# A change to a kernel

A Trainium2 kernel in raw Bass for eight cores. Each change is traced through the code before it is run; then its result is given, and at the end why.

## The inputs

From the reference program:

~~~python
kernel_name = 'mk_seq_preln_d1_jaxref_2048_c44570'
def setup_inputs(seed: int = 0):
    np.random.seed(seed)
    _w = jnp.asarray
    def _L0_attn_setup():
        import jax, jax.numpy as jnp
        import numpy as np
        B, T, D_MODEL = (4, 2048, 2048)
        NUM_HEADS, HEAD_SIZE = (16, 128)
        MODEL_SIZE = 2048
        key = jax.random.key(seed)
        ks = jax.random.split(key, 9)
        s = 0.02 / np.sqrt(D_MODEL)
        so = 0.02 / np.sqrt(NUM_HEADS * HEAD_SIZE)
        return {'query': jax.random.normal(ks[0], (B, T, D_MODEL), jnp.float32), 'w_q': jax.random.normal(ks[1], (D_MODEL, NUM_HEADS * HEAD_SIZE), jnp.float32) * s, 'b_q': jnp.zeros((NUM_HEADS * HEAD_SIZE,), jnp.float32), 'w_k': jax.random.normal(ks[2], (D_MODEL, NUM_HEADS * HEAD_SIZE), jnp.float32) * s, 'b_k': jnp.zeros((NUM_HEADS * HEAD_SIZE,), jnp.float32), 'w_v': jax.random.normal(ks[3], (D_MODEL, NUM_HEADS * HEAD_SIZE), jnp.float32) * s, 'b_v': jnp.zeros((NUM_HEADS * HEAD_SIZE,), jnp.float32), 'w_o': jax.random.normal(ks[4], (NUM_HEADS * HEAD_SIZE, MODEL_SIZE), jnp.float32) * so, 'b_o': jnp.zeros((MODEL_SIZE,), jnp.float32)}
    _L0_attn_in = _L0_attn_setup()
    def _L0_ffn_setup():
        import jax, jax.numpy as jnp
        import numpy as np
        B, S, D, H = (4, 2048, 2048, 8192)
        def fwht(x):
            orig_shape = x.shape
            n = orig_shape[-1]
            x = x.reshape(-1, n)
            h = 1
            while h < n:
                xb = x.reshape(-1, n // (2 * h), 2, h)
                a = xb[:, :, 0, :]
                b = xb[:, :, 1, :]
                x = jnp.stack([a + b, a - b], axis=2).reshape(-1, n)
                h *= 2
            scale = jnp.asarray(1.0 / np.sqrt(n), dtype=x.dtype)
            return (x * scale).reshape(orig_shape)
        key = jax.random.key(seed)
        kx, k1, k2, k3 = jax.random.split(key, 4)
        x = jax.random.normal(kx, (B, S, D), dtype=jnp.float32)
        W1 = jax.random.normal(k1, (H, D), dtype=jnp.float32) * (1.0 / np.sqrt(D))
        W2 = jax.random.normal(k2, (D, H), dtype=jnp.float32) * (1.0 / np.sqrt(H))
        W3 = jax.random.normal(k3, (H, D), dtype=jnp.float32) * (1.0 / np.sqrt(D))
        return {'x': x, 'W1': W1, 'W2': W2, 'W3': W3}
    _L0_ffn_in = _L0_ffn_setup()
    _d = {
        "L0_attn_query": _L0_attn_in["query"],
        "L0_attn_w_q": _L0_attn_in["w_q"],
        "L0_attn_b_q": _L0_attn_in["b_q"],
        "L0_attn_w_k": _L0_attn_in["w_k"],
        "L0_attn_b_k": _L0_attn_in["b_k"],
        "L0_attn_w_v": _L0_attn_in["w_v"],
        "L0_attn_b_v": _L0_attn_in["b_v"],
        "L0_attn_w_o": _L0_attn_in["w_o"],
        "L0_attn_b_o": _L0_attn_in["b_o"],
        "L0_ffn_W1": _L0_ffn_in["W1"],
        "L0_ffn_W2": _L0_ffn_in["W2"],
        "L0_ffn_W3": _L0_ffn_in["W3"],
    }
    _x0 = _d["L0_attn_query"]
    _d["L0_attn_query"] = jax.random.normal(jax.random.fold_in(jax.random.key(seed), 1), (4, 2048, 2048), dtype=_x0.dtype)
    del _x0
    return _d
~~~

## The kernel

This version passes the check below. Parts that the changes do not touch are left out, as marked.

~~~python
import contextlib
import numpy as np
import ml_dtypes
import concourse.bass as bass
import concourse.mybir as mybir
from concourse.bass_utils import run_bass_kernel_spmd
F32 = mybir.dt.float32
BF16 = mybir.dt.bfloat16
AF = mybir.ActivationFunctionType
ALU = mybir.AluOpType
D = 2048
T = 2048
TQ = 1024
NH = 16
HD = 128
HF = 8192
NDC = D // 128
NTC = T // 128
NQC = TQ // 128
NHB = HF // 128
NG = 8
SCALE = float(1.0 / np.sqrt(HD))
FW_SCALE = float(1.0 / np.sqrt(HF))
EPS = 1e-5
KB = 1024
AR_BYTES = 207 * KB
SPLIT = 60
LAG = 12
def key_cols(s):
    return 256 * (s + 1)
def fills(u):
    s = u % 8
    first = (u // 8) * 20 + (2 * s if s < 4 else 8 + 3 * (s - 4))
    return list(range(first, first + (2 if s < 4 else 3)))
def butterfly_order():
    def ready(base, size):
        if size == 1:
            return []
        h = size // 2
        return ready(base, h) + ready(base + h, h) + [(i, h, base + size - 1) for i in range(base, base + h)]
    body = [p for p in ready(0, 32) + ready(32, 32) if p[2] < SPLIT]
    late = [p[:2] for p in ready(32, 32) if p[2] >= SPLIT]
    steps, at = [], 0
    for n in range(2 * SPLIT + 2):
        now = []
        while at < len(body) and len(now) < 4 and body[at][2] <= (n - 3) // 2:
            now.append(body[at])
            at += 1
        steps.append(now)
    assert at == len(body), at
    return steps, late, [(i, 32) for i in range(32)]
def butterfly_places(pairs):
    place = list(range(NHB))
    free = NHB
    moves = []
    for i, dist in pairs:
        a, b = place[i], place[i + dist]
        moves.append((a, b, free))
        place[i], place[i + dist], free = free, a, b
    return moves, place
def ffn_sequence():
    return ([(hb, qb) for hb in range(SPLIT) for qb in range(2)] +
            [(hb, qb) for qb in range(2) for hb in range(SPLIT, NHB)])
def down_sequence():
    out = [(0, c) for c in range(LAG)]
    for c in range(LAG, 64):
        out += [(0, c), (1, c - LAG)]
    return out + [(1, c) for c in range(64 - LAG, 64)]
def build_nc():
    nc = bass.Bass("TRN2", target_bir_lowering=False)
    x_h = nc.dram_tensor("x", [T, D], F32, kind="ExternalInput").ap()
    wq_h = nc.dram_tensor("wq", [NG * 128, NDC * 256], F32, kind="ExternalInput").ap()
    wk_h = nc.dram_tensor("wk", [NG * 128, NDC * 256], F32, kind="ExternalInput").ap()
    wv_h = nc.dram_tensor("wv", [NG * 128, NDC * 256], F32, kind="ExternalInput").ap()
    wo_h = nc.dram_tensor("wo", [4 * 128, 16 * 512], F32, kind="ExternalInput").ap()
    bqkv_h = nc.dram_tensor("bqkv", [128, 48], F32, kind="ExternalInput").ap()
    bob_h = nc.dram_tensor("bob", [128, D], F32, kind="ExternalInput").ap()
    w13_h = nc.dram_tensor("w13", [NHB * 128, 2 * D], F32, kind="ExternalInput").ap()
    w2_h = nc.dram_tensor("w2", [64 * 128, 4 * 512], F32, kind="ExternalInput").ap()
    mask_h = nc.dram_tensor("maskt", [128, 256], F32, kind="ExternalInput").ap()
    h128_h = nc.dram_tensor("h128", [128, 128], BF16, kind="ExternalInput").ap()
    idb_h = nc.dram_tensor("identb", [128, 128], BF16, kind="ExternalInput").ap()
    out_h = nc.dram_tensor("out", [TQ, D], F32, kind="ExternalOutput").ap()
    x1_hbm = nc.dram_tensor("x1_spill", [TQ, D], F32, kind="Internal").ap()
    x_own = x_h.rearrange("(t w p) n -> p t w n", w=2, p=128)
    steps, late, top = butterfly_order()
    body_pairs = [p[:2] for now in steps for p in now]
    moves, place = butterfly_places(body_pairs + late + top)
    n_body = len(body_pairs)
    n_late = len(late)
    ffn_seq = ffn_sequence()
# ... lines 92 to 94 left out
    def top_done(half, i):
        if half == 0:
            return 2 * (n_body + n_late + 2 * i + 1)
        return 2 * (n_body + 2 * n_late + 32 + i + 1)
    es = contextlib.ExitStack()
    with es:
        arena = es.enter_context(nc.sbuf_tensor("arena", [128, AR_BYTES], mybir.dt.uint8))[:, :]
        psum = es.enter_context(nc.psum_tensor("pfd", [128, 4096], F32))[:, :]
        psum_bf = psum.bitcast(BF16)
        pair = [psum[:, i * 1024:(i + 1) * 1024] for i in range(4)]
        def view(off, dtype, elems):
            size = 4 if dtype == F32 else 2
            assert off + elems * size <= AR_BYTES, (off, elems)
            return arena[:, off:off + elems * size].bitcast(dtype)
        def pf(bank):
            return psum[:, bank * 512:(bank + 1) * 512]
        def pbf(bank):
            return psum_bf[:, bank * 1024:(bank + 1) * 1024]
        identb = view(0, BF16, 128)
# ... lines 114 to 121 left out
        bn6 = view(1024, F32, NQC * 4 * 6)
# ... lines 123 to 127 left out
        mv = view(2304, F32, NQC * 2)
        sd2 = view(2368, F32, NQC)
        rs2 = view(2432, F32, NQC)
        kT_g = [view(192 * KB, BF16, 2 * T), view(4 * KB, BF16, 2 * T)]
        qT_g = [view((12 + 4 * i) * KB, BF16, 2 * TQ) for i in range(2)]
        v_g = [view((20 + 8 * i) * KB, BF16, NTC * 256) for i in range(2)]
        pr = [view((36 + 4 * i) * KB, BF16, T) for i in range(3)]
        ptT = [view(48 * KB, BF16, 8 * 512), view(56 * KB, BF16, 16 * 512)]
        ptT3 = [ptT[i].rearrange("p (c q) -> p c q", q=512) for i in range(2)]
        xlnT = view(72 * KB, BF16, NDC * T)
        xlnT3 = xlnT.rearrange("p (c t) -> p c t", c=NDC)
        xlnT5 = xlnT.rearrange("p (c s w t) -> p c s w t", c=NDC, w=2, t=128)
        attnT = view(136 * KB, BF16, NDC * TQ)
        wk_s = view(168 * KB, BF16, NDC * 256)
        wq_s = view(176 * KB, BF16, NDC * 256)
        wv_s = view(184 * KB, BF16, NDC * 256)
        mask_sb = view(200 * KB, F32, 256)
        xrow = [view(at * KB, F32, D) for at in (136, 144, 152, 160, 56, 64, 4)]
        n_x = len(xrow)
        xln = pr
        bob_s = view(192 * KB, F32, D)
        x1 = view(72 * KB, F32, NQC * D)
        x1_3 = x1.rearrange("p (t n) -> p t n", t=NQC)
        wo_sv = [view((168 + 16 * i) * KB, BF16, 16 * 512) for i in range(2)]
        xln2 = [view(68 * KB, BF16, D), view(202 * KB, BF16, D)]
        xln2T = [view((4 + 16 * i) * KB, BF16, NDC * 512) for i in range(2)]
        xln2T3 = [v.rearrange("p (c t) -> p c t", c=NDC) for v in xln2T]
        w13_s = [view((36 + 8 * i) * KB, BF16, 2 * D) for i in range(4)]
        silu_sb = [view((68 + i) * KB, BF16, 512) for i in range(2)]
        slot_at = [136 + 2 * i for i in range(32)] + [72 + 2 * i for i in range(32)] + [200]
        hid = [view(at * KB, BF16, TQ) for at in slot_at]
        ring_at = [202, 4, 8, 12, 16, 36, 40, 44, 48, 52, 56, 20, 24, 28, 32]
        ring_free = [0, 124, 124, 124, 124, 125, 125, 126, 126, 127, 127, 128, 128, 128, 128]
        ring = [view(at * KB, BF16, 4 * 512) for at in ring_at]
        out_sb = [view((60 + 2 * i) * KB, F32, 512) for i in range(4)]
        n_ring = len(ring)
        def sem(name):
            return es.enter_context(nc.semaphore(name))
        d_ident, d_const = sem("d_ident"), sem("d_const")
        d_x = [sem(f"d_x{i}") for i in range(n_x)]
        d_wq, d_wk, d_wv = sem("d_wq"), sem("d_wk"), sem("d_wv")
        d_wo = [sem(f"d_wo{i}") for i in range(2)]
        d_pt = [sem(f"d_pt{i}") for i in range(4)]
        d_bob, d_x1out = sem("d_bob"), sem("d_x1out")
        d_xres = [sem(f"d_xres{i}") for i in range(4)]
        d_w13 = [sem(f"d_w13_{i}") for i in range(4)]
        d_w2 = [sem(f"d_w2_{i}") for i in range(n_ring)]
        d_x1in = [sem(f"d_x1in{i}") for i in range(4)]
        d_out = [sem(f"d_out{i}") for i in range(4)]
        p_ln1, p_kq, p_v, p_qk = sem("p_ln1"), sem("p_kq"), sem("p_v"), sem("p_qk")
        p_av, p_o, p_ln2 = sem("p_av"), sem("p_o"), sem("p_ln2")
        p_gl, p_h, p_down, p_w2free = sem("p_gl"), sem("p_h"), sem("p_down"), sem("p_w2free")
        a_sd1, a_ap1, a_ev1 = sem("a_sd1"), sem("a_ap1"), sem("a_ev1")
        a_kq, a_exp = sem("a_kq"), sem("a_exp")
        a_sd2, a_ev2, a_silu, a_h = sem("a_sd2"), sem("a_ev2"), sem("a_silu"), sem("a_h")
        v_set, v_bn1, v_mv1, v_rs1, v_nb1, v_ap1 = (sem("v_set"), sem("v_bn1"), sem("v_mv1"), sem("v_rs1"),
                                                    sem("v_nb1"), sem("v_ap1"))
        v_v, v_mask, v_max, v_rl, v_scale = sem("v_v"), sem("v_mask"), sem("v_max"), sem("v_rl"), sem("v_scale")
        v_attn = sem("v_attn")
        v_x1, v_bn, v_mv, v_rs2, v_ap2 = sem("v_x1"), sem("v_bn"), sem("v_mv"), sem("v_rs2"), sem("v_ap2")
        v_hid, v_bf, v_out = sem("v_hid"), sem("v_bf"), sem("v_out")
        g_xb = sem("g_xb")
        block = es.enter_context(nc.Block())
        @block.sync
        def _(e):
            def load_x(tc):
                e.dma_start(out=xrow[tc % n_x][:, :],
                            in_=x_h[tc * 128:(tc + 1) * 128, :]).then_inc(d_x[tc % n_x], 16)
# ... lines 196 to 198 left out
                e.wait_ge(v_ap1, tc - n_x + 1)
                e.wait_ge(a_ap1, tc - n_x + 1)
                load_x(tc)
            for U in range(8 * NH):
                s, head = U % 8, U // 8
                grp = s // 4
                if U == 16 * (NG - 1) + 8:
                    e.dma_start(out=bob_s[:, :], in_=bob_h[:, :]).then_inc(d_bob, 16)
                e.wait_ge(v_scale, U + 1)
                if head > 0 and s % 4 == 0:
                    e.wait_ge(p_av, 2 * head - 1 + grp)
                e.dma_start_transpose(out=ptT3[grp][:, 0:2 * s + 2, (s % 4) * 128:(s % 4 + 1) * 128],
                                      in_=pr[U % 3][:, 0:key_cols(s)]).then_inc(d_pt[U % 4], 16)
            for t in range(NQC):
                e.wait_ge(v_x1, 24 + t + 1)
                e.dma_start(out=x1_hbm[t * 128:(t + 1) * 128, :],
                            in_=x1[:, t * D:(t + 1) * D]).then_inc(d_x1out, 16)
            e.wait_ge(d_x1out, 16 * NQC)
            e.wait_ge(p_gl, n_ffn)
            for g in range(8):
                db, half = g // 2, g % 2
                cols = slice(db * 512, (db + 1) * 512)
                for q in range(4):
                    t = half * 4 + q
# ... lines 223 to 234 left out
        def _(e):
            for g in range(NG):
# ... lines 237 to 241 left out
                if g == 1:
                    e.wait_ge(p_kq, 10)
                elif g > 1:
                    e.wait_ge(p_kq, 12 * (g - 1) + 8)
                e.dma_start(out=wk_s[:, :], in_=wk_h[rows, :]).then_inc(d_wk, 16)
# ... lines 247 to 250 left out
                e.dma_start(out=wq_s[:, :], in_=wq_h[rows, :]).then_inc(d_wq, 16)
                if g > 0:
                    e.wait_ge(p_v, 16 * g)
                    e.dma_start(out=wv_s[:, :], in_=wv_h[rows, :]).then_inc(d_wv, 16)
            e.wait_ge(p_kq, 12 * NG)
            e.dma_start(out=wo_sv[0][:, :], in_=wo_h[0:128, :]).then_inc(d_wo[0], 16)
            e.wait_ge(p_v, 16 * NG)
            for db in range(4):
                e.dma_start(out=x1_3[:, :, db * 512:(db + 1) * 512],
                            in_=x_own[:, :, 0, db * 512:(db + 1) * 512]).then_inc(d_xres[db], 16)
            e.wait_ge(d_bob, 16)
            for db in range(4):
                e.wait_ge(d_xres[db], 16)
                for t in range(NQC):
                    part = x1[:, t * D + db * 512:t * D + (db + 1) * 512]
                    e.tensor_tensor(out=part, in0=part, in1=bob_s[:, db * 512:(db + 1) * 512],
                                    op=ALU.add).then_inc(g_xb, 1)
            e.wait_ge(p_v, 16 * NG)
            e.wait_ge(g_xb, 32)
            e.dma_start(out=wo_sv[1][:, :], in_=wo_h[128:256, :]).then_inc(d_wo[1], 16)
            for db in range(2, 4):
                e.wait_ge(p_o, 8 * (db - 1))
                e.dma_start(out=wo_sv[db - 2][:, :],
                            in_=wo_h[db * 128:(db + 1) * 128, :]).then_inc(d_wo[db - 2], 16)
            e.wait_ge(p_av, 2 * NH)
            for hb in range(NHB):
                if hb >= 4:
                    e.wait_ge(p_gl, 2 * (hb - 4) + 2)
                e.dma_start(out=w13_s[hb % 4][:, :],
                            in_=w13_h[hb * 128:(hb + 1) * 128, :]).then_inc(d_w13[hb % 4], 16)
            for c in range(64):
                r = c % n_ring
                if c == 0:
                    e.wait_ge(p_ln2, NQC)
                elif c < n_ring:
                    e.wait_ge(p_gl, ring_free[r])
                elif (c - n_ring) % 16 == 15:
                    e.wait_ge(p_down, 8 * ((c - n_ring) // 16) + 8)
                else:
                    e.wait_ge(p_w2free, c - n_ring + 1 - (c - n_ring) // 16)
                e.dma_start(out=ring[r][:, :], in_=w2_h[c * 128:(c + 1) * 128, :]).then_inc(d_w2[r], 16)
        @block.tensor
        def _(e):
            def kq_part(it, n, is_k, i, dcs):
                if dcs[0] == 0:
# ... lines 296 to 298 left out
                    elif it >= 2:
                        e.wait_ge(v_v, 16 * it - 1 + n)
                    if is_k and i == 0:
                        e.wait_ge(d_wk, 16 * (it + 1))
# ... lines 303 to 315 left out
                if dcs[-1] == NDC - 1:
                    ins.then_inc(p_kq, 1)
            def v_group(it, tc, bank):
                if tc == 0:
                    e.wait_ge(d_wv, 16 * (it + 1))
                for dc in range(NDC):
                    ins = e.matmul(pf(bank)[:, 0:256], xlnT3[:, dc, tc * 128:(tc + 1) * 128],
                                   wv_s[:, dc * 256:(dc + 1) * 256],
                                   start=(dc == 0), stop=(dc == NDC - 1))
                ins.then_inc(p_v, 1)
            e.wait_ge(d_ident, 16)
            n = 0
            for j in range(NTC + 1):
                if j < NTC:
# ... lines 330 to 333 left out
                    for dc in range(NDC):
                        ins = e.transpose(pbf(2 * (j % 2) + dc // 8)[:, (dc % 8) * 128:(dc % 8 + 1) * 128],
                                          xln[j % 3][:, dc * 128:(dc + 1) * 128], identb[:, :])
                    ins.then_inc(p_ln1, 1)
                if j >= 1:
                    e.wait_ge(a_ev1, 2 * j)
                    if j >= 3:
                        e.wait_ge(v_v, j - 2)
                    v_group(0, j - 1, 6 + (j - 1) % 2)
                if j >= 1 and j % 4 == 0:
# ... lines 344 to 346 left out
                if j >= 1 and j % 8 == 0:
                    for hh in range(2):
                        kq_part(0, n, False, 2 * (j // 8 - 1) + hh, range(NDC))
                        n += 1
            def fill(it, f):
                if f < 24:
                    n, part = f // 2, f % 2
                    kq_part(it, n, n < 8, n if n < 8 else n - 8, range(8 * part, 8 * part + 8))
                else:
                    tc = f - 24
                    if tc < 2:
                        e.wait_ge(a_kq, 12 * it + 11 + tc)
                    else:
                        e.wait_ge(v_v, 16 * it + tc - 1)
                    v_group(it, tc, 4 + tc % 2)
            def logits(U):
                s, head = U % 8, U // 8
                g, hh = head // 2, head % 2
                if U % 16 == 0:
                    e.wait_ge(a_kq, 12 * (g + 1))
                if s == 0 or s >= 4:
                    if U > 0:
                        e.wait_ge(a_exp, U)
                elif U > 1:
                    e.wait_ge(a_exp, U - 1)
                base = 1024 * (s % 2) if s < 4 else 0
                for lo in range(0, key_cols(s), 512):
                    hi = min(lo + 512, key_cols(s))
                    ins = e.matmul(psum[:, base + lo:base + hi],
                                   qT_g[g % 2][:, hh * TQ + s * 128:hh * TQ + (s + 1) * 128],
                                   kT_g[g % 2][:, hh * T + lo:hh * T + hi], start=True, stop=True)
                ins.then_inc(p_qk, 1)
            def weighted_values(head, grp):
                g, hh = head // 2, head % 2
                for k in range(4):
                    e.wait_ge(d_pt[k], 16 * (2 * head + grp + 1))
                e.wait_ge(v_v, 16 * (g + 1))
                if 2 * head + grp > 0:
                    e.wait_ge(v_attn, 2 * head + grp)
                last = 8 * grp + 7
                for c in range(last + 1):
                    lo = 128 * max(0, c // 2 - 4 * grp)
                    ins = e.matmul(pf(7)[:, lo:512],
                                   v_g[g % 2][:, c * 256 + hh * 128:c * 256 + (hh + 1) * 128],
                                   ptT[grp][:, c * 512 + lo:(c + 1) * 512],
                                   start=(c == 0), stop=(c == last))
                ins.then_inc(p_av, 1)
            for U in range(8 * NH):
                s, it = U % 8, U // 16 + 1
                units = fills(U % 16) if it < NG else []
                logits(U)
                for f in units[0:2]:
                    fill(it, f)
                if s == 6:
                    weighted_values(U // 8, 0)
                if U > 2 and s == 2:
                    weighted_values(U // 8 - 1, 1)
                for f in units[2:]:
                    fill(it, f)
            weighted_values(NH - 1, 1)
            e.wait_ge(v_attn, 2 * NH)
            def ln2_transposes(t):
                e.wait_ge(v_ap2, t + 1)
                if t >= 2:
                    e.wait_ge(a_ev2, 2 * (t - 1))
                for dc in range(NDC):
                    ins = e.transpose(pbf(4 + 2 * (t % 2) + dc // 8)[:, (dc % 8) * 128:(dc % 8 + 1) * 128],
                                      xln2[t % 2][:, dc * 128:(dc + 1) * 128], identb[:, :])
                ins.then_inc(p_ln2, 1)
            for db in range(4):
                e.wait_ge(d_wo[db % 2], 16 * (db // 2 + 1))
                for t in range(NQC):
                    n = db * 8 + t
                    if n >= 4:
                        e.wait_ge(v_x1, n - 3)
                    for hc in range(16):
                        ins = e.matmul(pf(n % 4), attnT[:, hc * TQ + t * 128:hc * TQ + (t + 1) * 128],
                                       wo_sv[db % 2][:, hc * 512:(hc + 1) * 512],
                                       start=(hc == 0), stop=(hc == 15))
                    ins.then_inc(p_o, 1)
                    if db == 3 and t >= 2:
                        ln2_transposes(t - 2)
            def hadamard(k, slot, lo, hi):
                if k >= 2:
                    e.wait_ge(a_h, k - 1)
                for h in range(lo, hi):
                    ins = e.matmul(pf(4 + 2 * (k % 2) + h - lo), h128_s[:, :],
                                   hid[slot][:, h * 512:(h + 1) * 512], start=True, stop=True)
                ins.then_inc(p_h, 1)
            e.wait_ge(v_x1, 32)
            for n, (hb, qb) in enumerate(ffn_seq):
                if qb == 0:
                    e.wait_ge(d_w13[hb % 4], 16 * (hb // 4 + 1))
# ... lines 440 to 446 left out
                for dc in range(NDC):
# ... lines 448 to 450 left out
                    ins = e.matmul(pf(2 * (n % 2) + 1), w[:, D + dc * 128:D + (dc + 1) * 128], rhs,
                                   start=(dc == 0), stop=(dc == NDC - 1))
                ins.then_inc(p_gl, 1)
                if n == 0:
                    ln2_transposes(6)
# ... lines 456 to 467 left out
            for half, c in down_seq:
# ... lines 469 to 472 left out
                if db == 0:
                    e.wait_ge(v_bf, top_done(half, 2 * part + 1))
                if half == 1 and c == 0:
                    e.wait_ge(a_h, 2 * NHB - SPLIT)
                for q in range(4):
# ... lines 478 to 484 left out
                    if part == 15:
                        ins.then_inc(p_down, 1)
                if half == 1 and part < 15:
                    ins.then_inc(p_w2free, 1)
        @block.scalar
        def _(e):
            def kq_evict(it, n, is_k, i):
                b, hh = i // 2, i % 2
                head = 2 * it + hh
                e.wait_ge(p_kq, 12 * it + n + 1)
                if it >= 2 and n == 0:
                    e.wait_ge(p_qk, 16 * (it - 1))
                if is_k:
                    e.activation(out=kT_g[it % 2][:, hh * T + b * 512:hh * T + (b + 1) * 512], in_=pf(4 + n % 2),
                                 func=AF.Identity, bias=bk_s[:, head:head + 1]).then_inc(a_kq, 1)
                else:
                    e.activation(out=qT_g[it % 2][:, hh * TQ + b * 512:hh * TQ + (b + 1) * 512], in_=pf(4 + n % 2),
                                 func=AF.Identity, bias=bqs_s[:, head:head + 1], scale=SCALE).then_inc(a_kq, 1)
# ... lines 503 to 537 left out
            def fill_evict(it, f):
                if f < 24 and f % 2 == 1:
                    n = f // 2
                    kq_evict(it, n, n < 8, n if n < 8 else n - 8)
            for U in range(8 * NH):
# ... lines 543 to 550 left out
                e.activation(out=pr[U % 3][:, 0:key_cols(s)], in_=psum[:, base:base + key_cols(s)], func=AF.Exp,
                             bias=nmax[:, U % 4:U % 4 + 1], accum_out=lsum[:, U % 4:U % 4 + 1]).then_inc(a_exp, 1)
                for f in units[1:]:
                    fill_evict(it, f)
            def ln2_evict(t):
                e.wait_ge(p_ln2, t + 1)
                if t == 0:
                    e.wait_ge(g_xb, 32)
                for part in range(2):
                    e.activation(out=xln2T3[t // 4][:, part * 8:(part + 1) * 8, (t % 4) * 128:(t % 4 + 1) * 128],
                                 in_=pbf(4 + 2 * (t % 2) + part).rearrange("p (c t) -> p c t", c=8),
                                 func=AF.Copy).then_inc(a_ev2, 1)
            for t in range(NQC):
                e.wait_ge(v_mv, t + 1)
                e.activation(out=sd2[:, t:t + 1], in_=mv[:, 2 * t + 1:2 * t + 2],
                             func=AF.Sqrt, bias=eps_col[:, :]).then_inc(a_sd2, 1)
                if t >= 2:
                    ln2_evict(t - 2)
            def hadamard_evict(k, slot, lo, hi):
                e.wait_ge(p_h, k + 1)
                e.activation(out=hid[slot][:, lo * 512:hi * 512],
                             in_=pair[2 + k % 2][:, 0:(hi - lo) * 512],
                             func=AF.Identity, scale=FW_SCALE).then_inc(a_h, 1)
            for n, (hb, qb) in enumerate(ffn_seq):
# ... lines 575 to 577 left out
                if n == 0:
                    e.wait_ge(p_ln2, NQC - 1)
                e.activation(out=silu_sb[n % 2][:, :], in_=pf(2 * (n % 2)), func=AF.Silu).then_inc(a_silu, 1)
                if n == 0:
                    ln2_evict(6)
# ... lines 583 to 591 left out
        def _(e):
            e.memset(eps_col[:, :], EPS).then_inc(v_set, 1)
            for i in range(NTC + 4):
                if i < NTC:
                    e.wait_ge(d_x[i % n_x], 16 * (i // n_x + 1))
                    for q in range(4):
                        at = (i % 2) * 24 + q * 6
                        e.bn_stats(bn1[:, at:at + 6], xrow[i % n_x][:, q * 512:(q + 1) * 512]).then_inc(v_bn1, 1)
                    e.wait_ge(v_bn1, 4 * i + 4)
                    e.bn_aggr(mv1[:, 2 * i:2 * i + 2], bn1[:, (i % 2) * 24:(i % 2 + 1) * 24]).then_inc(v_mv1, 1)
                if 1 <= i <= NTC:
                    t = i - 1
# ... lines 604 to 617 left out
                if i >= 4:
                    t = i - 4
                    e.wait_ge(p_v, t + 1)
                    e.tensor_copy(v_g[0][:, t * 256:(t + 1) * 256], pf(6 + t % 2)[:, 0:256]).then_inc(v_v, 1)
            def v_evict(it, f):
                if f >= 24:
                    tc = f - 24
                    e.wait_ge(p_v, 16 * it + tc + 1)
                    if tc == 0 and it >= 2:
                        e.wait_ge(p_av, 4 * (it - 1))
                    e.tensor_copy(v_g[it % 2][:, tc * 256:(tc + 1) * 256], pf(4 + tc % 2)[:, 0:256]).then_inc(v_v, 1)
            def attention_out(head, grp):
                e.wait_ge(p_av, 2 * head + grp + 1)
                e.tensor_scalar(out=attnT[:, head * TQ + grp * 512:head * TQ + (grp + 1) * 512], in0=pf(7),
                                scalar1=bv_s[:, head:head + 1], scalar2=None, op0=ALU.add).then_inc(v_attn, 1)
            for U in range(8 * NH):
                s, it = U % 8, U // 16 + 1
                units = fills(U % 16) if it < NG else []
                col = slice(U % 4, U % 4 + 1)
                base = 1024 * (s % 2) if s < 4 else 0
                last = psum[:, base + key_cols(s) - 256:base + key_cols(s)]
                e.wait_ge(p_qk, U + 1)
                e.tensor_tensor(out=last, in0=last, in1=mask_sb[:, :], op=ALU.add).then_inc(v_mask, 1)
                e.wait_ge(v_mask, U + 1)
                e.tensor_reduce(nmax[:, col], psum[:, base:base + key_cols(s)], axis=mybir.AxisListType.X,
                                op=ALU.max, negate=True).then_inc(v_max, 1)
                for f in units[0:2]:
                    v_evict(it, f)
                e.wait_ge(a_exp, U + 1)
                e.reciprocal(rl[:, col], lsum[:, col]).then_inc(v_rl, 1)
                e.wait_ge(v_rl, U + 1)
                probs = pr[U % 3][:, 0:key_cols(s)]
                e.tensor_scalar(out=probs, in0=probs, scalar1=rl[:, col], scalar2=None,
                                op0=ALU.mult).then_inc(v_scale, 1)
                if s == 6:
                    attention_out(U // 8, 0)
                if U > 2 and s == 2:
                    attention_out(U // 8 - 1, 1)
                for f in units[2:]:
                    v_evict(it, f)
            attention_out(NH - 1, 1)
            def ln2_apply(t):
                e.wait_ge(a_sd2, t + 1)
                e.reciprocal(rs2[:, t:t + 1], sd2[:, t:t + 1]).then_inc(v_rs2, 1)
                if t >= 2:
                    e.wait_ge(p_ln2, t - 1)
                e.wait_ge(v_rs2, t + 1)
                e.tensor_scalar(out=xln2[t % 2][:, :], in0=x1[:, t * D:(t + 1) * D],
                                scalar1=mv[:, 2 * t:2 * t + 1], scalar2=rs2[:, t:t + 1],
                                op0=ALU.subtract, op1=ALU.mult).then_inc(v_ap2, 1)
            for db in range(4):
                for t in range(NQC):
                    n = db * 8 + t
                    part = x1[:, t * D + db * 512:t * D + (db + 1) * 512]
                    e.wait_ge(p_o, n + 1)
                    e.wait_ge(g_xb, n + 1)
                    e.tensor_tensor(out=part, in0=part, in1=pf(n % 4), op=ALU.add).then_inc(v_x1, 1)
                    e.wait_ge(v_x1, n + 1)
                    e.bn_stats(bn6[:, (t * 4 + db) * 6:(t * 4 + db + 1) * 6], part).then_inc(v_bn, 1)
                    if db == 3:
                        e.wait_ge(v_bn, n + 1)
                        e.bn_aggr(mv[:, 2 * t:2 * t + 2], bn6[:, t * 24:(t + 1) * 24]).then_inc(v_mv, 1)
                        if t >= 1:
                            ln2_apply(t - 1)
            ln2_apply(7)
            def product(n):
                hb, qb = ffn_seq[n]
                e.wait_ge(a_silu, n + 1)
                if n == 0:
                    e.wait_ge(d_x1out, 16 * NQC)
                e.tensor_tensor(out=hid[hb][:, qb * 512:(qb + 1) * 512], in0=silu_sb[n % 2][:, :],
                                in1=pf(2 * (n % 2) + 1), op=ALU.mult).then_inc(v_hid, 1)
            def butterfly(move, done, lo, hi):
                a, b, f = moves[move]
                if done > 0:
                    e.wait_ge(v_bf, 2 * done)
                e.tensor_tensor(out=hid[f][:, lo:hi], in0=hid[a][:, lo:hi], in1=hid[b][:, lo:hi],
                                op=ALU.add).then_inc(v_bf, 1)
                e.tensor_tensor(out=hid[a][:, lo:hi], in0=hid[a][:, lo:hi], in1=hid[b][:, lo:hi],
                                op=ALU.subtract).then_inc(v_bf, 1)
# ... lines 698 to 727 left out
            for g in range(8):
                half = g % 2
                for q in range(4):
                    e.wait_ge(p_down, 4 * g + q + 1)
                    e.wait_ge(d_x1in[q], 16 * (g + 1))
                    e.tensor_tensor(out=out_sb[q][:, :], in0=out_sb[q][:, :], in1=pf(4 * half + q),
                                    op=ALU.add).then_inc(v_out, 1)
    return nc
_NC_CACHE = None
def _get_nc():
    global _NC_CACHE
    if _NC_CACHE is None:
        _NC_CACHE = build_nc()
    return _NC_CACHE
def _hadamard(n):
    h = np.array([[1.0]], dtype=np.float32)
    while h.shape[0] < n:
        h = np.block([[h, h], [h, -h]])
    return h.astype(np.float32)
# ... lines 747 to 785 left out
def kernel(**inputs):
    in_maps = prep_in_maps(**inputs)
    nc = _get_nc()
    res = run_bass_kernel_spmd(nc, in_maps, core_ids=list(range(8)))
    out = np.empty((4, T, D), dtype=np.float32)
    for c in range(8):
        b, half = c // 2, c % 2
        out[b].reshape(8, 2, 128, D)[:, half] = res.results[c]["out"].reshape(8, 128, D)
    return out
~~~

## The check

Each version is built for the chip and then run in the instruction-level simulator with its race detector on. The run must end, and the outputs must be finite and agree with the reference within bounds. A version can fail by a data race, a semaphore race, a deadlock, NaN or inf, wrong values, a read of memory that it has not written, or a refusal by the build. The simulator fills memory that was never written with NaN and refuses most reads of bytes that still belong to an earlier tile.

## Change 1, to the kernel above

~~~diff
--- before.py
+++ after.py
@@ -32,6 +32,15 @@
     s = u % 8
     first = (u // 8) * 20 + (2 * s if s < 4 else 8 + 3 * (s - 4))
     return list(range(first, first + (2 if s < 4 else 3)))
+def partial_units(u):
+    each = (0, 1, 2, 2, 2, 3, 3, 3)
+    first = 16 * (u // 8) + sum(each[:u % 8])
+    return list(range(first, first + each[u % 8]))
+def projection_order():
+    out = []
+    for t in range(NQC):
+        out += [(2, t), (0, t), (1, t)]
+    return out + [(3, t) for t in range(NQC)]
 def butterfly_order():
     def ready(base, size):
         if size == 1:
@@ -82,6 +91,8 @@
     idb_h = nc.dram_tensor("identb", [128, 128], BF16, kind="ExternalInput").ap()
     out_h = nc.dram_tensor("out", [TQ, D], F32, kind="ExternalOutput").ap()
     x1_hbm = nc.dram_tensor("x1_spill", [TQ, D], F32, kind="Internal").ap()
+    wo_tail_src = wo_h.rearrange("(d p) n -> p d n", p=128)
+    out_order = projection_order()
     x_own = x_h.rearrange("(t w p) n -> p t w n", w=2, p=128)
     steps, late, top = butterfly_order()
     body_pairs = [p[:2] for now in steps for p in now]
@@ -145,7 +156,8 @@
         xrow = [view(at * KB, F32, D) for at in (136, 144, 152, 160, 56, 64, 4)]
         n_x = len(xrow)
         xln = pr
-        bob_s = view(192 * KB, F32, D)
+        bob_s = [view(202 * KB, F32, 1024), view(20 * KB, F32, 1024)]
+        wo_tail = view(12 * KB, BF16, 2 * 2 * 512)
         x1 = view(72 * KB, F32, NQC * D)
         x1_3 = x1.rearrange("p (t n) -> p t n", t=NQC)
         wo_sv = [view((168 + 16 * i) * KB, BF16, 16 * 512) for i in range(2)]
@@ -168,13 +180,15 @@
         d_wq, d_wk, d_wv = sem("d_wq"), sem("d_wk"), sem("d_wv")
         d_wo = [sem(f"d_wo{i}") for i in range(2)]
         d_pt = [sem(f"d_pt{i}") for i in range(4)]
-        d_bob, d_x1out = sem("d_bob"), sem("d_x1out")
-        d_xres = [sem(f"d_xres{i}") for i in range(4)]
+        d_bob, d_x1out = [sem(f"d_bob{i}") for i in range(2)], sem("d_x1out")
+        d_wotail = sem("d_wotail")
+        d_xres = [sem(f"d_xres{i}") for i in range(8)]
         d_w13 = [sem(f"d_w13_{i}") for i in range(4)]
         d_w2 = [sem(f"d_w2_{i}") for i in range(n_ring)]
         d_x1in = [sem(f"d_x1in{i}") for i in range(4)]
         d_out = [sem(f"d_out{i}") for i in range(4)]
         p_ln1, p_kq, p_v, p_qk = sem("p_ln1"), sem("p_kq"), sem("p_v"), sem("p_qk")
+        p_part = sem("p_part")
         p_av, p_o, p_ln2 = sem("p_av"), sem("p_o"), sem("p_ln2")
         p_gl, p_h, p_down, p_w2free = sem("p_gl"), sem("p_h"), sem("p_down"), sem("p_w2free")
         a_sd1, a_ap1, a_ev1 = sem("a_sd1"), sem("a_ap1"), sem("a_ev1")
@@ -183,7 +197,7 @@
         v_set, v_bn1, v_mv1, v_rs1, v_nb1, v_ap1 = (sem("v_set"), sem("v_bn1"), sem("v_mv1"), sem("v_rs1"),
                                                     sem("v_nb1"), sem("v_ap1"))
         v_v, v_mask, v_max, v_rl, v_scale = sem("v_v"), sem("v_mask"), sem("v_max"), sem("v_rl"), sem("v_scale")
-        v_attn = sem("v_attn")
+        v_attn, v_part = sem("v_attn"), sem("v_part")
         v_x1, v_bn, v_mv, v_rs2, v_ap2 = sem("v_x1"), sem("v_bn"), sem("v_mv"), sem("v_rs2"), sem("v_ap2")
         v_hid, v_bf, v_out = sem("v_hid"), sem("v_bf"), sem("v_out")
         g_xb = sem("g_xb")
@@ -202,8 +216,8 @@
             for U in range(8 * NH):
                 s, head = U % 8, U // 8
                 grp = s // 4
-                if U == 16 * (NG - 1) + 8:
-                    e.dma_start(out=bob_s[:, :], in_=bob_h[:, :]).then_inc(d_bob, 16)
+                if U == 16 * (NG - 1) - 8:
+                    e.dma_start(out=bob_s[0][:, :], in_=bob_h[:, 0:1024]).then_inc(d_bob[0], 16)
                 e.wait_ge(v_scale, U + 1)
                 if head > 0 and s % 4 == 0:
                     e.wait_ge(p_av, 2 * head - 1 + grp)
@@ -254,24 +268,43 @@
                     e.dma_start(out=wv_s[:, :], in_=wv_h[rows, :]).then_inc(d_wv, 16)
             e.wait_ge(p_kq, 12 * NG)
             e.dma_start(out=wo_sv[0][:, :], in_=wo_h[0:128, :]).then_inc(d_wo[0], 16)
-            e.wait_ge(p_v, 16 * NG)
-            for db in range(4):
-                e.dma_start(out=x1_3[:, :, db * 512:(db + 1) * 512],
-                            in_=x_own[:, :, 0, db * 512:(db + 1) * 512]).then_inc(d_xres[db], 16)
-            e.wait_ge(d_bob, 16)
-            for db in range(4):
-                e.wait_ge(d_xres[db], 16)
-                for t in range(NQC):
+            e.wait_ge(p_qk, 16 * (NG - 1))
+            e.dma_start(out=wo_tail.rearrange("p (d n) -> p d n", d=2),
+                        in_=wo_tail_src[:, 0:2, 14 * 512:16 * 512]).then_inc(d_wotail, 16)
+            def load_own(k, db, t0, t1):
+                e.dma_start(out=x1_3[:, t0:t1, db * 512:(db + 1) * 512],
+                            in_=x_own[:, t0:t1, 0, db * 512:(db + 1) * 512]).then_inc(d_xres[k], 16)
+            def add_bias(db, t0, t1):
+                for t in range(t0, t1):
                     part = x1[:, t * D + db * 512:t * D + (db + 1) * 512]
-                    e.tensor_tensor(out=part, in0=part, in1=bob_s[:, db * 512:(db + 1) * 512],
+                    e.tensor_tensor(out=part, in0=part, in1=bob_s[db // 2][:, (db % 2) * 512:(db % 2 + 1) * 512],
                                     op=ALU.add).then_inc(g_xb, 1)
             e.wait_ge(p_v, 16 * NG)
-            e.wait_ge(g_xb, 32)
+            for k in range(4):
+                load_own(k, 0, 2 * k, 2 * k + 2)
             e.dma_start(out=wo_sv[1][:, :], in_=wo_h[128:256, :]).then_inc(d_wo[1], 16)
+            for k in range(2):
+                load_own(4 + k, 1, 4 * k, 4 * k + 4)
+            e.wait_ge(d_bob[0], 16)
+            for k in range(4):
+                e.wait_ge(d_xres[k], 16)
+                add_bias(0, 2 * k, 2 * k + 2)
+            e.wait_ge(p_av, 4 * (NG - 1))
+            e.dma_start(out=bob_s[1][:, :], in_=bob_h[:, 1024:2048]).then_inc(d_bob[1], 16)
+            for k in range(2):
+                e.wait_ge(d_xres[4 + k], 16)
+                add_bias(1, 4 * k, 4 * k + 4)
+            e.wait_ge(p_part, 8)
+            e.dma_start(out=wo_sv[0][:, :], in_=wo_h[256:384, :]).then_inc(d_wo[0], 16)
             for db in range(2, 4):
-                e.wait_ge(p_o, 8 * (db - 1))
-                e.dma_start(out=wo_sv[db - 2][:, :],
-                            in_=wo_h[db * 128:(db + 1) * 128, :]).then_inc(d_wo[db - 2], 16)
+                load_own(4 + db, db, 0, NQC)
+            e.wait_ge(d_bob[1], 16)
+            e.wait_ge(d_xres[6], 16)
+            add_bias(2, 0, NQC)
+            e.wait_ge(p_part, 16)
+            e.dma_start(out=wo_sv[1][:, :], in_=wo_h[384:512, :]).then_inc(d_wo[1], 16)
+            e.wait_ge(d_xres[7], 16)
+            add_bias(3, 0, NQC)
             e.wait_ge(p_av, 2 * NH)
             for hb in range(NHB):
                 if hb >= 4:
@@ -391,20 +424,69 @@
                                    ptT[grp][:, c * 512 + lo:(c + 1) * 512],
                                    start=(c == 0), stop=(c == last))
                 ins.then_inc(p_av, 1)
+            def partial(f):
+                n = f // 2
+                db, t = n // 8, n % 8
+                if f % 2 == 0:
+                    if f == 0:
+                        e.wait_ge(v_attn, 4 * (NG - 1))
+                    if t == 0:
+                        e.wait_ge(d_wo[db], 16)
+                    if n < 2:
+                        e.wait_ge(v_v, 16 * NG - 1 + n)
+                    else:
+                        e.wait_ge(v_part, n - 1)
+                for hc in range(7 * (f % 2), 7 * (f % 2) + 7):
+                    ins = e.matmul(pf(4 + n % 2), attnT[:, hc * TQ + t * 128:hc * TQ + (t + 1) * 128],
+                                   wo_sv[db][:, hc * 512:(hc + 1) * 512], start=(hc == 0), stop=(hc == 13))
+                if f % 2 == 1:
+                    ins.then_inc(p_part, 1)
+            def fill_any(U, f):
+                if U // 16 + 1 < NG:
+                    fill(U // 16 + 1, f)
+                else:
+                    partial(f)
             for U in range(8 * NH):
-                s, it = U % 8, U // 16 + 1
-                units = fills(U % 16) if it < NG else []
+                s = U % 8
+                units = fills(U % 16) if U // 16 + 1 < NG else partial_units(U % 16)
                 logits(U)
                 for f in units[0:2]:
-                    fill(it, f)
+                    fill_any(U, f)
                 if s == 6:
                     weighted_values(U // 8, 0)
                 if U > 2 and s == 2:
                     weighted_values(U // 8 - 1, 1)
                 for f in units[2:]:
-                    fill(it, f)
+                    fill_any(U, f)
+            def project(m):
+                db, t = out_order[m]
+                if m == 0:
+                    e.wait_ge(d_wo[0], 32)
+                    e.wait_ge(d_wotail, 16)
+                    e.wait_ge(v_attn, 2 * NH - 1)
+                if m == 12:
+                    e.wait_ge(v_attn, 2 * NH)
+                if m == 24:
+                    e.wait_ge(d_wo[1], 32)
+                    e.wait_ge(a_exp, 8 * NH)
+                if m < 2:
+                    e.wait_ge(v_part, 15 + m)
+                elif 3 <= m < 24:
+                    e.wait_ge(v_x1, m - 2)
+                elif m >= 28:
+                    e.wait_ge(v_x1, m - 3)
+                bank = 4 + m % 3 if m < 24 else m % 4
+                for hc in range(0 if db >= 2 else 14, 16):
+                    if db >= 2:
+                        rhs = wo_sv[db - 2][:, hc * 512:(hc + 1) * 512]
+                    else:
+                        rhs = wo_tail[:, (2 * db + hc - 14) * 512:(2 * db + hc - 13) * 512]
+                    ins = e.matmul(pf(bank), attnT[:, hc * TQ + t * 128:hc * TQ + (t + 1) * 128], rhs,
+                                   start=(hc == (0 if db >= 2 else 14)), stop=(hc == 15))
+                ins.then_inc(p_o, 1)
+            for m in range(9):
+                project(m)
             weighted_values(NH - 1, 1)
-            e.wait_ge(v_attn, 2 * NH)
             def ln2_transposes(t):
                 e.wait_ge(v_ap2, t + 1)
                 if t >= 2:
@@ -413,19 +495,10 @@
                     ins = e.transpose(pbf(4 + 2 * (t % 2) + dc // 8)[:, (dc % 8) * 128:(dc % 8 + 1) * 128],
                                       xln2[t % 2][:, dc * 128:(dc + 1) * 128], identb[:, :])
                 ins.then_inc(p_ln2, 1)
-            for db in range(4):
-                e.wait_ge(d_wo[db % 2], 16 * (db // 2 + 1))
-                for t in range(NQC):
-                    n = db * 8 + t
-                    if n >= 4:
-                        e.wait_ge(v_x1, n - 3)
-                    for hc in range(16):
-                        ins = e.matmul(pf(n % 4), attnT[:, hc * TQ + t * 128:hc * TQ + (t + 1) * 128],
-                                       wo_sv[db % 2][:, hc * 512:(hc + 1) * 512],
-                                       start=(hc == 0), stop=(hc == 15))
-                    ins.then_inc(p_o, 1)
-                    if db == 3 and t >= 2:
-                        ln2_transposes(t - 2)
+            for m in range(9, 32):
+                project(m)
+                if m >= 26:
+                    ln2_transposes(m - 26)
             def hadamard(k, slot, lo, hi):
                 if k >= 2:
                     e.wait_ge(a_h, k - 1)
@@ -630,9 +703,22 @@
                 e.wait_ge(p_av, 2 * head + grp + 1)
                 e.tensor_scalar(out=attnT[:, head * TQ + grp * 512:head * TQ + (grp + 1) * 512], in0=pf(7),
                                 scalar1=bv_s[:, head:head + 1], scalar2=None, op0=ALU.add).then_inc(v_attn, 1)
+            def partial_out(f):
+                if f % 2 == 1:
+                    n = f // 2
+                    db, t = n // 8, n % 8
+                    part = x1[:, t * D + db * 512:t * D + (db + 1) * 512]
+                    e.wait_ge(p_part, n + 1)
+                    e.wait_ge(g_xb, n + 1)
+                    e.tensor_tensor(out=part, in0=part, in1=pf(4 + n % 2), op=ALU.add).then_inc(v_part, 1)
+            def evict_any(U, f):
+                if U // 16 + 1 < NG:
+                    v_evict(U // 16 + 1, f)
+                else:
+                    partial_out(f)
             for U in range(8 * NH):
-                s, it = U % 8, U // 16 + 1
-                units = fills(U % 16) if it < NG else []
+                s = U % 8
+                units = fills(U % 16) if U // 16 + 1 < NG else partial_units(U % 16)
                 col = slice(U % 4, U % 4 + 1)
                 base = 1024 * (s % 2) if s < 4 else 0
                 last = psum[:, base + key_cols(s) - 256:base + key_cols(s)]
@@ -642,7 +728,7 @@
                 e.tensor_reduce(nmax[:, col], psum[:, base:base + key_cols(s)], axis=mybir.AxisListType.X,
                                 op=ALU.max, negate=True).then_inc(v_max, 1)
                 for f in units[0:2]:
-                    v_evict(it, f)
+                    evict_any(U, f)
                 e.wait_ge(a_exp, U + 1)
                 e.reciprocal(rl[:, col], lsum[:, col]).then_inc(v_rl, 1)
                 e.wait_ge(v_rl, U + 1)
@@ -654,8 +740,7 @@
                 if U > 2 and s == 2:
                     attention_out(U // 8 - 1, 1)
                 for f in units[2:]:
-                    v_evict(it, f)
-            attention_out(NH - 1, 1)
+                    evict_any(U, f)
             def ln2_apply(t):
                 e.wait_ge(a_sd2, t + 1)
                 e.reciprocal(rs2[:, t:t + 1], sd2[:, t:t + 1]).then_inc(v_rs2, 1)
@@ -665,20 +750,23 @@
                 e.tensor_scalar(out=xln2[t % 2][:, :], in0=x1[:, t * D:(t + 1) * D],
                                 scalar1=mv[:, 2 * t:2 * t + 1], scalar2=rs2[:, t:t + 1],
                                 op0=ALU.subtract, op1=ALU.mult).then_inc(v_ap2, 1)
-            for db in range(4):
-                for t in range(NQC):
-                    n = db * 8 + t
-                    part = x1[:, t * D + db * 512:t * D + (db + 1) * 512]
-                    e.wait_ge(p_o, n + 1)
-                    e.wait_ge(g_xb, n + 1)
-                    e.tensor_tensor(out=part, in0=part, in1=pf(n % 4), op=ALU.add).then_inc(v_x1, 1)
-                    e.wait_ge(v_x1, n + 1)
-                    e.bn_stats(bn6[:, (t * 4 + db) * 6:(t * 4 + db + 1) * 6], part).then_inc(v_bn, 1)
-                    if db == 3:
-                        e.wait_ge(v_bn, n + 1)
-                        e.bn_aggr(mv[:, 2 * t:2 * t + 2], bn6[:, t * 24:(t + 1) * 24]).then_inc(v_mv, 1)
-                        if t >= 1:
-                            ln2_apply(t - 1)
+            for m, (db, t) in enumerate(out_order):
+                if m == 9:
+                    attention_out(NH - 1, 1)
+                part = x1[:, t * D + db * 512:t * D + (db + 1) * 512]
+                e.wait_ge(p_o, m + 1)
+                if db >= 2:
+                    e.wait_ge(g_xb, db * 8 + t + 1)
+                else:
+                    e.wait_ge(v_part, db * 8 + t + 1)
+                e.tensor_tensor(out=part, in0=part, in1=pf(4 + m % 3 if m < 24 else m % 4), op=ALU.add).then_inc(v_x1, 1)
+                e.wait_ge(v_x1, m + 1)
+                e.bn_stats(bn6[:, (t * 4 + db) * 6:(t * 4 + db + 1) * 6], part).then_inc(v_bn, 1)
+                if db == 3:
+                    e.wait_ge(v_bn, m + 1)
+                    e.bn_aggr(mv[:, 2 * t:2 * t + 2], bn6[:, t * 24:(t + 1) * 24]).then_inc(v_mv, 1)
+                    if t >= 1:
+                        ln2_apply(t - 1)
             ln2_apply(7)
             def product(n):
                 hb, qb = ffn_seq[n]
~~~

### Trace

1. Diff, in order.
- Helpers `partial_units` (32 half-units over 16 values of U) and `projection_order` (32 pairs db, t).
- `bob_s` becomes two 4 KiB halves at 202 KB and 20 KB. `wo_tail` is 4 KiB at 12 KB.
- Semaphores: `d_bob` x2, `d_wotail`, `d_xres` x8, `p_part`, `v_part`.
- sync: the bias load moves to U = 104 and covers columns 0:1024.
- gpsimd: `wo_tail`, x1 and bias are loaded in pieces; `add_bias` by ranges; wo reloads wait on `p_part`.
- tensor: `partial(f)` on banks 4 and 5 during U = 112..127; `project(m)` on banks 4 to 6, then 0 to 3; `weighted_values(15,1)` after m = 8.
- vector: `partial_out`; the last `attention_out` moves to m == 9; x1 sums follow `out_order`.

2. Helpers. `each` sums to 16. U%16 = 0 gives [], 1 gives [0], 2 gives [1, 2], 3 gives [3, 4], 7 gives [13, 14, 15], 8 gives [], 9 gives [16], 15 gives [29, 30, 31]. So there are 32 half-units and 16 results (db 0 and 1, t 0..7). `out_order` puts (2,t), (0,t), (1,t) at m = 3t, 3t+1, 3t+2, and (3,t) at 24+t. All 32 pairs appear once.

3. Does `bob_s[0]` (202..206 KB) meet a live buffer at U = 104? `mask_sb` ends at 201 KB, and `xln2[1]` and `ring[0]` are written much later. `ln2_apply(1)` writes `xln2[1]` after the vector engine has waited `g_xb` at 17 or more, which counts all 16 adds of db 0 and 1. That closes it. `bob_s[1]` (20..24 KB) lies in `v_g[0]`, whose last reader is group 6, `weighted_values(13,1)`, giving `p_av` = 28. The load waits `p_av, 4 * (NG - 1)` = 28. Later `xln2T[1]` overwrites it, behind `g_xb` 32.

4. `wo_tail` (12..16 KB) lies in `qT_g[0]`, last read by the logits of U = 111, so `p_qk` = 112; the load waits `16 * (NG - 1)` = 112. Its last readers are m = 22 and 23, and `xln2T[0]` is written only after `p_ln2` 1, issued after m = 26. The skill states that TensorE's matmuls complete in program order, so the reads are over. The size is 2*2*512*2 = 4096 bytes, which fits exactly.

5. The wo and x1 loads. `wo_sv[0]` (168..184) follows `p_kq` 96. `wo_sv[1]` (184..200) covers `wv_s` and `kT_g[0]`: `p_v` 128 and `p_qk` 112 have been waited. x1 over `xlnT` follows `p_v` 128. The fills of it = 7 run in U = 96..111 and number 40 = 24 + 16, so `p_v` does reach 128. The casting and source forms stay on gpsimd, where the DMA engine page of the Trainium skill puts casts.

6. Now the first trips of the new tensor loop for U >= 112. At U = 112 the units are [], `logits(112)` runs, s = 0, and nothing else is issued. At U = 113, s = 1 and the units are [0]: `for f in units[0:2]: fill_any(U, f)` calls `partial(0)`, since 113 // 16 + 1 = 8 is not below NG. In it: `if f == 0: e.wait_ge(v_attn, 4 * (NG - 1))`, that is `v_attn` >= 28.
Who makes 28? The only increments are in `attention_out`. In the vector loop, (h, 0) comes at U = 8h+6 and (h, 1) at U = 8h+10. By U = 113 the (h, 0) calls for h = 0..13 have come (14, the last at U = 110) and the (h, 1) calls for h = 0..12 (13, the last at U = 106). The sum is 27. The 28th is `attention_out(13, 1)` at U = 114.

7. Can the vector engine run ahead to U = 114 and give the 28th while the tensor engine waits at U = 113? `attention_out(13, 1)` begins with `e.wait_ge(p_av, 2 * head + grp + 1)` = 28. The matching increment is in `weighted_values(13, 1)`, called by the tensor engine under `if U > 2 and s == 2`, with U // 8 - 1 = 13: U = 114. That stands after `partial(0)` in the tensor engine's own instruction stream. Besides, the vector engine needs `p_qk` 115 to enter U = 114, and the tensor engine has issued only `logits(113)`, so `p_qk` = 114.
Is there another increment of `p_av`? It occurs only in `weighted_values`, and no call of it for head 13, group 1 stands earlier: the sole out-of-loop call is `weighted_values(NH - 1, 1)`. The printed lines close the cycle: the tensor engine waits on `v_attn` 28, the vector engine waits on the tensor engine.

8. Could the other engines break it? gpsimd waits on `p_av` 28 for `bob_s[1]`, a wait and not a source. sync needs `v_scale` 115 next. scalar waits on the tensor engine's logits for U = 114. None of them writes `v_attn` or `p_av`. Timing does not matter either; the values are fixed by program order.

9. The count of 28 itself is right for the data: `partial` reads heads hc 0..13, both 128-column groups of t, so all of heads 0..13 must be in `attnT`. The wait is not too strict in meaning; it stands one U too early in the tensor order.

10. Remaining places, briefly. Project banks: m = 0 and 1 wait `v_part` 15 and 16 (banks 4 and 5 last read by n = 14 and 15); m = 2 takes bank 6, idle since the prologue; m = 3..23 wait `v_x1` m-2 for the user three back; m = 24..27 take banks 0..3 after `a_exp` 128; m >= 28 wait the user four back. `v_attn` 31 covers (15, 0), made at U = 126 after (14, 1) at 122, and t < 4 needs no more; m = 12 waits 32. `weighted_values(15,1)` uses bank 7 alone. `partial_out` has one PSUM operand and one in SBUF, which is legal for VectorE. These close.

11. The wait in step 6 is met on every schedule, before any of the `project` code runs. No race was found in the printed lines reached before it (the waits in steps 3 to 5 close them). The unseen parts of `kq_part` are not on this path. The forecast is a hang: tensor stuck at U = 113 on `v_attn` 28 with the value at 27.

Verdict before the run: it deadlocks (chance of passing: 3 in 100).

### Result

The version deadlocked.

~~~text
DeadlockException: Deadlock detected!
simulate(): machine quiescent with 5 timeline(s) still parked — deadlock:
  Core 0: DVE waits for PE, PE waits for DVE.
  Core 0: DVE is stuck at I-16192 (EventSemaphore, just before kernel.py:726): p_qk (Sem160) is 114 and must be >= 115. PE I-5922 (Matmult, kernel.py:408) would add 1, but comes 12 instructions after I-5910, where PE is stuck; 13 more instructions would add to it.
  Core 0: PE is stuck at I-5910 (EventSemaphore, just before kernel.py:440): v_attn (Sem189) is 27 and must be >= 28. DVE I-16204 (TensorScalarPtr, kernel.py:704) would add 1, but comes 12 instructions after I-16192, where DVE is stuck; 4 more instructions would add to it.
  Core 0: ACT is stuck at I-14152 (EventSemaphore, just before kernel.py:624): v_max (Sem186) is 114 and must be >= 115. DVE I-16195 (TensorReduce, kernel.py:728) would add 1, but comes 3 instructions after I-16192, where DVE is stuck; 13 more instructions would add to it.
  Core 0: SP is stuck at I-336 (EventSemaphore, just before kernel.py:224): v_scale (Sem188) is 114 and must be >= 115. DVE I-16202 (TensorScalarPtr, kernel.py:736) would add 1, but comes 10 instructions after I-16192, where DVE is stuck; 13 more instructions would add to it.
  Core 0: PL is stuck at I-588 (EventSemaphore, just before kernel.py:293): p_av (Sem162) is 27 and must be >= 28. PE I-5959 (Matmult, kernel.py:422) would add 1, but comes 49 instructions after I-5910, where PE is stuck; 4 more instructions would add to it.
~~~

## Trying a fix

Steps 6 and 7 found it: PE at I-5910 is `partial(0)`'s `v_attn` 28 (value 27), DVE at I-16192 is `p_qk` 115. Tiles t = 0..3 read only group 0, complete at 27; 28 is first needed by t = 4, f = 8, at U = 117.

~~~diff
--- before.py
+++ after.py
@@ -430,4 +430,6 @@
                 if f % 2 == 0:
                     if f == 0:
+                        e.wait_ge(v_attn, 4 * (NG - 1) - 1)
+                    if f == 8:
                         e.wait_ge(v_attn, 4 * (NG - 1))
                     if t == 0:
~~~

Count 27 comes from `attention_out(13, 0)` at U = 110, so U = 113 proceeds. Count 28 comes at U = 114, before f = 8 at U = 117. Each `v_part` wait recounts to an earlier DVE unit, and `g_xb` 1 to 8 precede Pool's `p_av` 28 wait. The risk is the project phase, which has never run; its bank and buffer waits recount as sufficient, but left-out lines remain. Chance of passing: 86 in 100.

The patched version passed the check.

The pass confirms that PE gets past U = 113 and that the project phase, which the stall had kept from running, ends with right values in the simulator; a chip was not run. The patch cures the fault and gives up no overlap. "28 is first needed by t = 4, f = 8" is false: f = 8 reads only heads 0 to 6, and head 13's group 1 is first read by f = 9, also at U = 117.

## Why change 1 failed

The rule, from the code, is that each engine's stream meets its waits in program order, so a wait must not count an increment that depends on a later instruction of the same stream. Before the change, PE waited for all of `attnT` only after its last `weighted_values`. A chip would hang too: the Trainium skill's page on hangs names an unsatisfiable set of semaphore waits as a cause.

The trace in hindsight. Steps 6 and 7 decided it, and they hold: the 28th increment depends on a call behind the wait.

Step 9 is false: "The wait is not too strict in meaning". `partial(0)` reads t = 0, columns 0 to 127 of each head, all in group 0, and group 1 begins at t = 4. Its premise "both 128-column groups of t" is false too: each t reads one 128-column slice of a head, which lies wholly in one 512-column group. Nor does `partial(0)` read heads 0 to 13: f even takes heads 0 to 6, and f odd takes 7 to 13.

Step 8 is false where "scalar waits on the tensor engine's logits for U = 114": the message has ACT on `v_max`. That clause rested on left-out lines.

The patched version keeps the buffer and bank plan of steps 3 to 5 and 10, and the simulator raised no objection there.

To carry over. When work is moved earlier in an engine's stream behind a counting wait, count the increments issued before that point and check that the last one needed does not depend on a later instruction of the same engine. Then ask which columns the first piece of work really reads, since a smaller count may be enough.
